# A change to a kernel

A Trainium2 kernel in Tile. Each change is traced through the code before it is run; then its result is given, and at the end why.

## The inputs

From the reference program:

~~~python
kernel_name = 'mk_adaln_ffn_d1_seqx_r2_f89b1b'
~~~

The reference program's inputs, by name, type and shape:

~~~text
x: float32 [8, 1024, 512]
cond_512: float32 [8, 256]
L0_cond_weight: float32 [512, 512]
L0_cond_bias: float32 [512]
L0_cond_affine_w: float32 [512, 256]
L0_cond_affine_b: float32 [512]
L0_ffn_router_w: float32 [64, 512]
L0_ffn_e_bias: float32 [64]
L0_ffn_gate_w: float32 [64, 512, 256]
L0_ffn_up_w: float32 [64, 512, 256]
L0_ffn_down_w: float32 [64, 256, 512]
L0_ffn_sh_gate_w: float32 [512, 1024]
L0_ffn_sh_up_w: float32 [512, 1024]
L0_ffn_sh_down_w: float32 [1024, 512]
~~~

## The kernel

This version passes the check below.

~~~python
from collections import deque
from contextlib import ExitStack
import concourse.bass as bass
import concourse.tile as tile
from concourse import mybir
from concourse._compat import with_exitstack
from concourse.masks import make_identity
F32 = mybir.dt.float32
F32R = mybir.dt.float32r
BF16 = mybir.dt.bfloat16
I32 = mybir.dt.int32
AF = mybir.ActivationFunctionType
ALU = mybir.AluOpType
AX = mybir.AxisListType
SYNC = mybir.DependencyInfo(mybir.DependencyClass.Sync, mybir.DependencyReason.DATA)
P = 128
C = 512
NB8 = 8
TOK = 8192
NG = 16
E = 64
H = 256
HS = 1024
CAP = TOK
SLOTS = 6
T_ALL = 576
T_STATIC = 528
BLOCK = 8
AHEAD = 5
@with_exitstack
def kernel_body(
    ctx: ExitStack,
    tc: tile.TileContext,
    x: bass.AP,
    cond_w: bass.AP,
    weight: bass.AP,
    bias: bass.AP,
    affine_w: bass.AP,
    affine_b: bass.AP,
    router_w: bass.AP,
    e_bias: bass.AP,
    gate_w: bass.AP,
    up_w: bass.AP,
    down_w: bass.AP,
    sh_gate_w: bass.AP,
    sh_up_w: bass.AP,
    sh_down_w: bass.AP,
    out: bass.AP,
):
    nc = tc.nc
    xf = x.rearrange("b l c -> (b l) c")
    EN = mybir.EngineType
    ordered = ExitStack()
    ordered.enter_context(tc.manual_schedule(engines={EN.PE, EN.Activation, EN.DVE, EN.SP}))
    dram = ctx.enter_context(tc.tile_pool(name="dram", bufs=1, space=bass.MemoryType.DRAM))
    wd = dram.tile([E, P, 6144], F32, name="wd")
    yd = dram.tile([TOK + P, C], F32, name="yd")
    tab = dram.tile([E * CAP + P, 2], I32, name="tab")
    const = ctx.enter_context(tc.tile_pool(name="const", bufs=1))
    psum = ctx.enter_context(tc.tile_pool(name="psum", bufs=1, space=bass.MemoryType.PSUM))
    def ps_gu(name):
        return psum.tile([P, 512], F32, tag="gu", bufs=2, name=name)
    def ps_dn(name):
        return psum.tile([P, 512], F32, tag="dn", bufs=4, name=name)
    def ps_tr(name):
        return psum.tile([P, 512], F32, tag="tr", bufs=1, name=name)
    def ps_rt(name):
        return psum.tile([P, 512], F32, tag="rt", bufs=1, name=name)
    idf = const.tile([P, P], F32, name="idf")
    make_identity(nc, idf)
    ones_bf = const.tile([P, P], BF16, name="ones_bf")
    nc.gpsimd.memset(ones_bf, 1.0)
    tri_bf = const.tile([P, P], BF16, name="tri_bf")
    nc.gpsimd.affine_select(
        tri_bf, ones_bf, pattern=[[1, P]], compare_op=ALU.is_gt, fill=0.0, base=0, channel_multiplier=-1
    )
    jmask = const.tile([P, 8, 8], F32, name="jmask")
    nc.gpsimd.memset(jmask, 0.0)
    for j in range(1, 8):
        nc.gpsimd.memset(jmask[:, j, 0:j], 1.0)
    base = const.tile([P, E], F32, name="base")
    base0 = const.tile([P, E], F32, name="base0")
    ebias = const.tile([P, E], F32, name="ebias")
    vals = const.tile([P, NG * 32, 2], I32, name="vals")
    posi = const.tile([P, NG * 32], I32, name="posi")
    low = const.tile([E, E], F32, name="low")
    onesf = const.tile([E, E], F32, name="onesf")
    nc.gpsimd.memset(onesf, 1.0)
    nc.gpsimd.affine_select(
        low, onesf, pattern=[[-1, E]], compare_op=ALU.is_gt, fill=0.0, base=0, channel_multiplier=1
    )
    eid64 = const.tile([E, 1], F32, name="eid64")
    nc.gpsimd.iota(eid64, pattern=[[0, 1]], base=-64 * 64, channel_multiplier=64, allow_small_or_imprecise_dtypes=True)
    wsp = ctx.enter_context(ExitStack())
    rpool = wsp.enter_context(tc.tile_pool(name="rpool", bufs=1))
    wpool = wsp.enter_context(tc.tile_pool(name="wpool", bufs=1))
    shp = wsp.enter_context(tc.tile_pool(name="shp", bufs=1))
    apool = wsp.enter_context(tc.tile_pool(name="apool", bufs=1))
    shw = {}
    def sh_load(j):
        gu = shp.tile([P, 2, 2, 512], F32R, name=f"shgu_{j}")
        for k, w_ in ((0, sh_gate_w), (1, sh_up_w)):
            rg = wpool.tile([P, 512], F32, tag="raw", bufs=3, name=f"shrg_{j}_{k}")
            nc.sync.dma_start(
                rg.rearrange("p (c f) -> p c f", c=4), w_[:, j * P : j * P + P].rearrange("(c p) f -> p c f", p=P)
            )
            nc.scalar.copy(gu[:, k, 0], rg)
            nc.vector.tensor_tensor(gu[:, k, 1], rg, gu[:, k, 0].bitcast(F32), ALU.subtract)
        rd = wpool.tile([P, 512], F32, tag="raw", bufs=3, name=f"shrd_{j}")
        nc.sync.dma_start(rd, sh_down_w[j * P : j * P + P, :])
        dn = shp.tile([P, 2, 512], F32R, name=f"shdn_{j}")
        nc.scalar.copy(dn[:, 0], rd)
        nc.vector.tensor_tensor(dn[:, 1], rd, dn[:, 0].bitcast(F32), ALU.subtract)
        shw[j] = (gu, dn)
    wth = apool.tile([P, 4, C], F32R, name="wth")
    wtl = apool.tile([P, 4, C], F32R, name="wtl")
    st = apool.tile([P, 4, NB8], F32, name="st")
    dt_ = apool.tile([P, 4, NB8], F32, name="dt_")
    bia = apool.tile([P, 4], F32, name="bia")
    rwt = apool.tile([P, 4, E], F32, name="rwt")
    xr = {}
    def x_load(g):
        xr[g] = []
        for t in range(4):
            v = apool.tile([P, C], F32, tag="xy", bufs=4, name=f"xr_{g}_{t}")
            r = g * 512 + t * P
            nc.sync.dma_start(v, xf[r : r + P, :])
            xr[g].append(v)
    aw = []
    for q in range(2):
        a_ = apool.tile([P, 2, 256], F32, tag="xb", bufs=3, name=f"aw_{q}")
        nc.sync.dma_start(a_, affine_w[q * 256 : q * 256 + 256, :].rearrange("(q p) d -> p q d", p=P))
        aw.append(a_)
    cw = apool.tile([NB8, 256], F32, tag="sg", name="cw")
    nc.sync.dma_start(cw, cond_w)
    ab = apool.tile([P, 4], F32, name="ab")
    nc.sync.dma_start(ab, affine_b.rearrange("(q p) -> p q", p=P))
    wr = []
    for q in range(4):
        a_ = apool.tile([P, C], F32, tag="yh", bufs=4, name=f"wr_{q}")
        nc.sync.dma_start(a_, weight[q * P : q * P + P, :])
        wr.append(a_)
    x_load(0)
    nc.sync.dma_start(bia, bias.rearrange("(q p) -> p q", p=P))
    rw = apool.tile([E, C], F32, tag="hh", bufs=2, name="rw")
    nc.sync.dma_start(rw, router_w)
    nc.sync.dma_start(ebias, e_bias.rearrange("(o e) -> o e", o=1).to_broadcast((P, E)))
    awt = [apool.tile([P, C], F32, tag="xb", bufs=3, name=f"awt_{d}") for d in range(2)]
    cwt = apool.tile([P, 2, NB8], F32, name="cwt")
    for d in range(2):
        pt = ps_gu(f"pawt_{d}")
        for q in range(4):
            nc.tensor.transpose(pt[:, q * P : q * P + P], aw[q // 2][:, q % 2, d * P : d * P + P], idf)
        nc.scalar.copy(awt[d], pt)
        pc = ps_rt(f"pcwt_{d}")
        nc.tensor.transpose(pc[:, :NB8], cw[:, d * P : d * P + P], idf[:NB8, :NB8])
        nc.vector.tensor_copy(cwt[:, d, :], pc[:, :NB8])
    pst = ps_rt("pst")
    for q in range(4):
        for d in range(2):
            nc.tensor.matmul(
                pst[:, q * NB8 : q * NB8 + NB8], awt[d][:, q * P : q * P + P], cwt[:, d, :], start=d == 0, stop=d == 1
            )
    for q in range(4):
        nc.vector.tensor_scalar(
            st[:, q, :], pst[:, q * NB8 : q * NB8 + NB8], 1.0 / 16.0, ab[:, q : q + 1], ALU.mult, ALU.add
        )
    s2 = apool.tile([P, 4, NB8], F32, name="s2")
    nc.vector.tensor_tensor(s2, st, st, ALU.mult)
    wt2 = [apool.tile([P, C], F32, tag="yl", bufs=4, name=f"wt2_{cc}") for cc in range(4)]
    for cc in range(4):
        pt = ps_dn(f"pwt_{cc}")
        for q in range(4):
            nc.tensor.transpose(pt[:, q * P : q * P + P], wr[q][:, cc * P : cc * P + P], idf)
        nc.scalar.copy(wth[:, cc, :], pt)
        nc.vector.tensor_tensor(wtl[:, cc, :], pt, wth[:, cc, :].bitcast(F32), ALU.subtract)
        nc.scalar.activation(wt2[cc], pt, AF.Square)
    xh = [None] * 4
    xl = [None] * 4
    def xt(g, cc):
        b = g // 2
        pt = ps_tr(f"xt_{g}_{cc}")
        for t in range(4):
            nc.tensor.transpose(pt[:, t * P : t * P + P], xr[g][t][:, cc * P : cc * P + P], idf)
        h_ = apool.tile([P, 512], F32R, tag="xh", bufs=4, name=f"xh_{g}_{cc}")
        l_ = apool.tile([P, 512], F32R, tag="xl", bufs=4, name=f"xl_{g}_{cc}")
        s = st[:, cc, b : b + 1]
        nc.scalar.activation(h_, pt, AF.Copy, scale=s)
        nc.vector.scalar_tensor_tensor(l_, pt, s, h_.bitcast(F32), ALU.mult, ALU.subtract)
        xh[cc], xl[cc] = h_, l_
    for cc in range(4):
        xt(0, cc)
    pd = ps_rt("pd")
    for q in range(4):
        for cc in range(4):
            nc.tensor.matmul(
                pd[:, q * NB8 : q * NB8 + NB8], wt2[cc][:, q * P : q * P + P], s2[:, cc, :], start=cc == 0, stop=cc == 3
            )
    dv = apool.tile([P, 32], F32, name="dv")
    nc.vector.tensor_scalar(dv, pd[:, :32], 1e-8, None, ALU.add)
    dq = apool.tile([P, 32], F32, name="dq")
    nc.scalar.activation(dq, dv, AF.Sqrt)
    d0 = apool.tile([P, 32], F32, name="d0")
    nc.vector.reciprocal(d0, dq)
    d1 = apool.tile([P, 32], F32, name="d1")
    nc.vector.tensor_tensor(d1, d0, d0, ALU.mult)
    nc.vector.tensor_tensor(d1, d1, dv, ALU.mult)
    nc.vector.tensor_scalar(d1, d1, -0.5, 1.5, ALU.mult, ALU.add)
    nc.vector.tensor_tensor(dt_.rearrange("p q b -> p (q b)"), d0, d1, ALU.mult)
    pr = ps_rt("pr")
    for cc in range(4):
        nc.tensor.transpose(pr[:, cc * E : cc * E + E], rw[:, cc * P : cc * P + P], idf[:E, :E])
    nc.vector.tensor_copy(rwt.rearrange("p c e -> p (c e)"), pr[:, : 4 * E])
    unit_raw = {}
    def unit_load(u):
        e, k = divmod(u, 6)
        raw = wpool.tile([P, 512], F32, tag="raw", bufs=3, name=f"raw_{u}")
        if k < 4:
            nc.sync.dma_start(raw[:, 0:H], gate_w[e, k * P : k * P + P, :])
            nc.sync.dma_start(raw[:, H : 2 * H], up_w[e, k * P : k * P + P, :])
        else:
            nc.sync.dma_start(raw, down_w[e, (k - 4) * P : (k - 4) * P + P, :])
        unit_raw[u] = raw
    def unit_split(u):
        raw = unit_raw.pop(u)
        sp_ = wpool.tile([P, 2, 512], F32R, tag="split", bufs=3, name=f"split_{u}")
        nc.scalar.copy(sp_[:, 0, :], raw)
        nc.vector.tensor_tensor(sp_[:, 1, :], raw, sp_[:, 0, :].bitcast(F32), ALU.subtract)
        return sp_
    n_units = 6 * E
    ustate = {"load": 0, "split": 0, "store": None, "acc": 0.0}
    def unit_step():
        if ustate["split"] >= n_units and ustate["store"] is None:
            return
        if ustate["store"] is not None:
            u, sp_ = ustate["store"]
            e, k = divmod(u, 6)
            nc.sync.dma_start(wd[e, :, k * 1024 : k * 1024 + 1024], sp_.rearrange("p b f -> p (b f)").bitcast(F32))
            ustate["store"] = None
        if ustate["split"] < ustate["load"]:
            u = ustate["split"]
            ustate["store"] = (u, unit_split(u))
            ustate["split"] += 1
        while ustate["load"] < min(n_units, ustate["split"] + 3):
            unit_load(ustate["load"])
            ustate["load"] += 1
    routing = deque()
    rate = [0.0]
    def advance():
        if routing:
            try:
                next(routing[0])
            except StopIteration:
                routing.popleft()
    def fill(n=1):
        for _ in range(n):
            advance()
        ustate["acc"] += rate[0]
        while ustate["acc"] >= 1.0:
            ustate["acc"] -= 1.0
            unit_step()
    scatters = []
    def route(g, lg):
        sc = rpool.tile([P, 256], F32, tag="sc", name=f"sc_{g}")
        nc.scalar.activation(sc, lg[:, :256], AF.Sigmoid)
        sb = rpool.tile([P, 256], F32, tag="r1", name=f"sb_{g}")
        nc.vector.tensor_tensor(
            sb.rearrange("p (t e) -> p t e", t=4),
            sc.rearrange("p (t e) -> p t e", t=4),
            ebias.unsqueeze(1).to_broadcast((P, 4, E)),
            ALU.add,
        )
        yield
        v = sb.rearrange("p (g i) -> p g i", i=8)
        h1 = rpool.tile([P, 32, 4], F32, tag="r2", name=f"h1_{g}")
        l1 = rpool.tile([P, 32, 4], F32, tag="r3", name=f"l1_{g}")
        nc.vector.tensor_tensor(h1, v[:, :, 0:4], v[:, :, 4:8], ALU.max)
        nc.vector.tensor_tensor(l1, v[:, :, 0:4], v[:, :, 4:8], ALU.min)
        h2 = rpool.tile([P, 32, 2], F32, tag="h2", name=f"h2_{g}")
        m2 = rpool.tile([P, 32, 2], F32, tag="m2", name=f"m2_{g}")
        l2 = rpool.tile([P, 32, 2], F32, tag="l2", name=f"l2_{g}")
        nc.vector.tensor_tensor(h2, h1[:, :, 0:2], h1[:, :, 2:4], ALU.max)
        nc.vector.tensor_tensor(m2, h1[:, :, 0:2], h1[:, :, 2:4], ALU.min)
        nc.vector.tensor_tensor(l2, l1[:, :, 0:2], l1[:, :, 2:4], ALU.max)
        nc.vector.tensor_tensor(l2, l2, m2, ALU.max)
        yield
        h3 = rpool.tile([P, 32, 1], F32, tag="h3", name=f"h3_{g}")
        m3 = rpool.tile([P, 32, 1], F32, tag="m3", name=f"m3_{g}")
        l3 = rpool.tile([P, 32, 1], F32, tag="l3", name=f"l3_{g}")
        nc.vector.tensor_tensor(h3, h2[:, :, 0:1], h2[:, :, 1:2], ALU.max)
        nc.vector.tensor_tensor(m3, h2[:, :, 0:1], h2[:, :, 1:2], ALU.min)
        nc.vector.tensor_tensor(l3, l2[:, :, 0:1], l2[:, :, 1:2], ALU.max)
        nc.vector.tensor_tensor(l3, l3, m3, ALU.max)
        gs = rpool.tile([P, 4, 8], F32, tag="gs", name=f"gs_{g}")
        nc.vector.tensor_tensor(gs.rearrange("p t i -> p (t i)"), h3.rearrange("p g o -> p (g o)"), l3.rearrange("p g o -> p (g o)"), ALU.add)
        yield
        gi = gs.unsqueeze(2).to_broadcast((P, 4, 8, 8))
        gj = gs.unsqueeze(3).to_broadcast((P, 4, 8, 8))
        gt = rpool.tile([P, 4, 8, 8], F32, tag="r2", name=f"gt_{g}")
        ge = rpool.tile([P, 4, 8, 8], F32, tag="r3", name=f"ge_{g}")
        nc.vector.tensor_tensor(gt, gi, gj, ALU.is_gt)
        nc.vector.tensor_tensor(ge, gi, gj, ALU.is_ge)
        yield
        nc.vector.tensor_tensor(
            ge.rearrange("p t j i -> p t (j i)"),
            ge.rearrange("p t j i -> p t (j i)"),
            jmask.rearrange("p j i -> p (j i)").unsqueeze(1).to_broadcast((P, 4, 64)),
            ALU.mult,
        )
        nc.vector.tensor_tensor(
            gt.rearrange("p t j i -> p (t j i)"), gt.rearrange("p t j i -> p (t j i)"), ge.rearrange("p t j i -> p (t j i)"), ALU.max
        )
        yield
        cnt = rpool.tile([P, 32], F32, tag="cnt", name=f"cnt_{g}")
        nc.vector.tensor_reduce(cnt, gt.rearrange("p t j i -> p (t j) i"), AX.X, ALU.add)
        pen = rpool.tile([P, 32], F32, tag="pen", name=f"pen_{g}")
        nc.vector.tensor_scalar(pen, cnt, 3.5, -1.0e30, ALU.is_gt, ALU.mult)
        msk = rpool.tile([P, 256], F32, tag="r3", name=f"msk_{g}")
        nc.vector.tensor_tensor(
            msk.rearrange("p (g i) -> p g i", i=8), v, pen.unsqueeze(2).to_broadcast((P, 32, 8)), ALU.add
        )
        yield
        mx = rpool.tile([P, 32], F32, tag="mx", name=f"mx_{g}")
        mr = rpool.tile([P, 256], F32, tag="r2", name=f"mr_{g}")
        for t in range(4):
            nc.vector.max(mx[:, t * 8 : t * 8 + 8], msk[:, t * E : t * E + E])
            if t == 1:
                yield
        for t in range(4):
            nc.vector.match_replace(mr[:, t * E : t * E + E], mx[:, t * 8 : t * 8 + 8], msk[:, t * E : t * E + E], -3.0e38)
            if t % 2 == 1:
                yield
        sel = rpool.tile([P, 256], BF16, tag="sel", name=f"sel_{g}")
        nc.vector.tensor_tensor(sel, mr, msk, ALU.is_lt)
        yield
        yield
        rk = ps_rt(f"rk_{g}")
        for t in range(4):
            for s in range(t + 1):
                nc.tensor.matmul(
                    rk[:, t * E : t * E + E],
                    tri_bf if s == t else ones_bf,
                    sel[:, s * E : s * E + E],
                    start=s == 0,
                    stop=s == t,
                )
        for s in range(4):
            nc.tensor.matmul(rk[:, 256 : 256 + E], ones_bf, sel[:, s * E : s * E + E], start=s == 0, stop=s == 3)
        yield
        pos = rpool.tile([P, 256], F32, tag="r1", name=f"pos_{g}")
        nc.vector.tensor_tensor(
            pos.rearrange("p (t e) -> p t e", t=4),
            rk[:, :256].rearrange("p (t e) -> p t e", t=4),
            base.unsqueeze(1).to_broadcast((P, 4, E)),
            ALU.add,
        )
        nc.vector.tensor_tensor(base, rk[:, 256 : 256 + E], base, ALU.add)
        nc.vector.tensor_tensor(pos, pos, sel, ALU.mult)
        yield
        p8 = rpool.tile([P, 32], F32, tag="p8", name=f"p8_{g}")
        for t in range(4):
            nc.vector.max(p8[:, t * 8 : t * 8 + 8], pos[:, t * E : t * E + E])
            if t == 1:
                yield
        nc.vector.tensor_scalar(posi[:, g * 32 : g * 32 + 32], p8, -1.0, None, ALU.add)
        w8 = rpool.tile([P, 32], F32, tag="w8", name=f"w8_{g}")
        jk = rpool.tile([P, E], F32, tag="jk", name=f"jk_{g}")
        for t in range(4):
            for k in range(8):
                i = t * 8 + k
                nc.vector.scalar_tensor_tensor(
                    jk, pos[:, t * E : t * E + E], p8[:, i : i + 1], sc[:, t * E : t * E + E], ALU.is_equal, ALU.mult, accum_out=w8[:, i : i + 1]
                )
                if k % 4 == 3:
                    yield
        den = rpool.tile([P, 4], F32, tag="den", name=f"den_{g}")
        nc.vector.tensor_reduce(den, w8.rearrange("p (t k) -> p t k", t=4), AX.X, ALU.add)
        nc.vector.tensor_scalar(den, den, 1e-20, None, ALU.add)
        nc.vector.reciprocal(den, den)
        nc.vector.tensor_tensor(
            vals[:, g * 32 : g * 32 + 32, 1].bitcast(F32).rearrange("p (t k) -> p t k", t=4),
            w8.rearrange("p (t k) -> p t k", t=4),
            den.unsqueeze(2).to_broadcast((P, 4, 8)),
            ALU.mult,
        )
        for i in range(g * 32, g * 32 + 32):
            d = nc.gpsimd.indirect_dma_start(
                tab[:, :], bass.IndirectOffsetOnAxis(ap=posi[:, i : i + 1], axis=0), vals[:, i, :], None
            )
            if scatters:
                tc.declare_no_dep(d.ins, group="tab", reason="every position is written once")
            tc.add_to_no_dep_group("tab", d.ins)
            scatters.append(d.ins)
    def cond(g):
        yts, yhs, yls = [], [], []
        b = g // 2
        for oc in range(4):
            p_ = ps_gu(f"cond_{g}_{oc}")
            n = 0
            for a_, b_ in ((wth, xh), (wtl, xh), (wth, xl)):
                for cc in range(4):
                    nc.tensor.matmul(p_, a_[:, cc, oc * P : oc * P + P], b_[cc], start=n == 0, stop=n == 11)
                    n += 1
            yt = apool.tile([P, 512], F32, tag="xy", bufs=4, name=f"yt_{g}_{oc}")
            nc.scalar.activation(yt, p_, AF.Identity, bias=bia[:, oc : oc + 1], scale=dt_[:, oc, b : b + 1])
            nc.vector.tensor_scalar(yt, yt, 256.0, -256.0, ALU.min, ALU.max)
            yh = apool.tile([P, 512], F32R, tag="yh", bufs=4, name=f"yh_{g}_{oc}")
            yl = apool.tile([P, 512], F32R, tag="yl", bufs=4, name=f"yl_{g}_{oc}")
            nc.scalar.copy(yh, yt)
            nc.vector.tensor_tensor(yl, yt, yh.bitcast(F32), ALU.subtract)
            yts.append(yt)
            yhs.append(yh)
            yls.append(yl)
            if oc < 3:
                fill()
        return yts, yhs, yls
    def rows(g, t, yts, lg):
        pt = ps_tr(f"yr_{g}_{t}")
        for oc in range(4):
            nc.tensor.transpose(pt[:, oc * P : oc * P + P], yts[oc][:, t * P : t * P + P], idf)
        for oc in range(4):
            nc.tensor.matmul(
                lg[:, t * E : t * E + E], yts[oc][:, t * P : t * P + P], rwt[:, oc, :], start=oc == 0, stop=oc == 3
            )
        yr = apool.tile([P, 512], F32, tag="yr", bufs=2, name=f"yr_{g}_{t}")
        nc.scalar.copy(yr, pt)
        r = g * 512 + t * P
        nc.sync.dma_start(yd[r : r + P, :], yr)
    def gu_half(g, j, half, yh, yl):
        gu = shw[j][0]
        p_ = ps_gu(f"gu_{g}_{j}_{half}")
        n = 0
        for b_, m_ in ((0, yh), (1, yh), (0, yl)):
            for cc in range(4):
                nc.tensor.matmul(p_, gu[:, half, b_, cc * P : cc * P + P], m_[cc], start=n == 0, stop=n == 11)
                n += 1
        return p_
    def hidden(g, j, pg, pu):
        sg = apool.tile([P, 512], F32, tag="sg", name=f"sg_{g}_{j}")
        nc.scalar.activation(sg, pg, AF.Silu)
        nc.vector.tensor_tensor(sg, sg, pu, ALU.mult)
        hh = apool.tile([P, 512], F32R, tag="hh", bufs=2, name=f"hh_{g}_{j}")
        hl = apool.tile([P, 512], F32R, tag="hl", bufs=2, name=f"hl_{g}_{j}")
        nc.scalar.copy(hh, sg)
        nc.vector.tensor_tensor(hl, sg, hh.bitcast(F32), ALU.subtract)
        return hh, hl
    def sh_down(j, pd_, hh, hl):
        dn = shw[j][1]
        for t in range(4):
            for n, (a_, b_) in enumerate(((hh, 0), (hh, 1), (hl, 0))):
                nc.tensor.matmul(
                    pd_[t], a_[:, t * P : t * P + P], dn[:, b_, :], start=j == 0 and n == 0, stop=j == 7 and n == 2
                )
    xbs = {}
    def xb_load(g, t):
        r = g * 512 + t * P
        xb = apool.tile([P, 512], F32, tag="xb", bufs=3, name=f"xb_{g}_{t}")
        nc.sync.dma_start(xb, xf[r : r + P, :])
        xbs[g, t] = xb
    def shared_out(g, pd_):
        for t in range(4):
            r = g * 512 + t * P
            xb = xbs.pop((g, t))
            nc.vector.tensor_tensor(xb, pd_[t], xb, ALU.add)
            nc.sync.dma_start(out[r : r + P, :], xb)
            if t == 0:
                xb_load(g, 3)
    iot = apool.tile([P, E], I32, name="iot")
    nc.gpsimd.iota(iot, pattern=[[CAP, E]], base=1, channel_multiplier=0)
    nc.vector.tensor_copy(base, iot)
    nc.vector.tensor_copy(base0, iot)
    tokid = apool.tile([P, NG * 4, 8], I32, tag="hh", bufs=2, name="tokid")
    nc.gpsimd.iota(tokid, pattern=[[P, NG * 4], [0, 8]], base=0, channel_multiplier=1)
    nc.vector.tensor_copy(vals[:, :, 0], tokid.rearrange("p a k -> p (a k)"))
    zrow = apool.tile([P, C], F32, tag="sg", name="zrow")
    nc.vector.memset(zrow, 0.0)
    padrow = apool.tile([P, P, 2], I32, tag="hh", bufs=2, name="padrow")
    nc.vector.memset(padrow, 0)
    padid = apool.tile([P, P], I32, tag="hl", bufs=2, name="padid")
    nc.gpsimd.iota(padid, pattern=[[1, P]], base=TOK, channel_multiplier=0)
    nc.vector.tensor_copy(padrow[:, :, 0], padid)
    for j in range(8):
        sh_load(j)
    nc.sync.dma_start(yd[TOK : TOK + P, :], zrow)
    nc.sync.dma_start(out[TOK : TOK + P, :], zrow)
    nc.sync.dma_start(
        tab[0 : E * CAP, :].rearrange("(p a j) s -> p a (j s)", p=P, j=P),
        padrow.rearrange("p j s -> p (j s)").unsqueeze(1).to_broadcast((P, 32, 2 * P)),
    )
    nc.sync.dma_start(
        tab[E * CAP :, :].rearrange("(o j) s -> o (j s)", o=1), padrow[0:1].rearrange("p j s -> p (j s)")
    )
    ys = cond(0)
    rate[0] = 1.22
    for g in range(NG):
        yts, yhs, yls = ys
        lg = ps_rt(f"lg_{g}")
        pd_ = None
        hs = None
        for j in range(8):
            pg = gu_half(g, j, 0, yhs, yls)
            if j < 2:
                rows(g, 2 * j, yts, lg)
            fill()
            pu = gu_half(g, j, 1, yhs, yls)
            if j < 2:
                rows(g, 2 * j + 1, yts, lg)
            if j == 1:
                routing.append(route(g, lg))
                if g + 1 < NG:
                    x_load(g + 1)
            if j > 0:
                if pd_ is None:
                    pd_ = [ps_dn(f"dn_{g}_{t}") for t in range(4)]
                sh_down(j - 1, pd_, *hs)
            hs = hidden(g, j, pg, pu)
            if j == 5:
                for t in range(3):
                    xb_load(g, t)
            fill(2)
            if g + 1 < NG and 3 <= j < 7:
                xt(g + 1, j - 3)
        if g + 1 < NG:
            while routing:
                advance()
            ys = cond(g + 1)
        sh_down(7, pd_, *hs)
        shared_out(g, pd_)
    while routing:
        fill()
    while ustate["split"] < n_units or ustate["store"] is not None:
        unit_step()
    wsp.close()
    metpool = ctx.enter_context(tc.tile_pool(name="metpool", bufs=1))
    met = metpool.tile([1, 4, T_ALL], I32, name="met")
    metp = metpool.tile([1, T_ALL], I32, name="metp")
    ntot = metpool.tile([1, 1], I32, name="ntot")
    with tc.tile_pool(name="mpool", bufs=1) as mp:
        def mt(shape, name, dt=F32):
            return mp.tile(shape, dt, name=name)
        irow = mt([E, T_ALL], "irow")
        nc.gpsimd.iota(irow, pattern=[[1, T_ALL]], base=0, channel_multiplier=0, allow_small_or_imprecise_dtypes=True)
        cf = mt([P, E], "cf")
        nc.vector.tensor_tensor(cf, base, base0, ALU.subtract)
        ci = mt([P, E], "ci", I32)
        nc.vector.tensor_scalar(ci, cf, float(P - 1), None, ALU.add)
        cs = mt([P, E], "cs", I32)
        nc.vector.tensor_scalar(cs, ci, 7, None, ALU.arith_shift_right)
        nt = mt([P, E], "nt")
        nc.vector.tensor_copy(nt, cs)
        total = mt([P, 1], "total")
        nc.vector.tensor_reduce(total, nt, AX.X, ALU.add)
        nc.vector.tensor_copy(ntot, total[0:1])
        ntr = nt[0:E, :]
        pc = ps_tr("pntc")
        nc.tensor.transpose(pc[0:E, :P], nt, idf)
        ntc = mt([E, 1], "ntc")
        nc.vector.tensor_copy(ntc, pc[0:E, 0:1])
        ne = mt([E, E], "ne")
        m_ = mt([E, 1], "m_")
        nc.vector.tensor_scalar(ne, ntr, 0.5, None, ALU.is_gt)
        nc.vector.tensor_reduce(m_, ne, AX.X, ALU.add)
        c1 = mt([E, E], "c1")
        nc.vector.tensor_scalar(c1, ntr, ntc, None, ALU.is_gt)
        c2 = mt([E, E], "c2")
        nc.vector.scalar_tensor_tensor(c2, ntr, ntc, low, ALU.is_equal, ALU.mult)
        nc.vector.tensor_tensor(c1, c1, c2, ALU.add)
        rk = mt([E, 1], "rk")
        nc.vector.tensor_reduce(rk, c1, AX.X, ALU.add)
        up_ = mt([E, 1], "up_")
        nc.vector.tensor_scalar(up_, rk, 2.0, None, ALU.mult)
        dn_ = mt([E, 1], "dn_")
        nc.vector.tensor_scalar(dn_, m_, 2.0, -1.0, ALU.mult, ALU.add)
        nc.vector.tensor_tensor(dn_, dn_, up_, ALU.subtract)
        pz = mt([E, 1], "pz")
        nc.vector.tensor_tensor(pz, up_, dn_, ALU.min)
        dg = mt([E, E], "dg")
        nc.vector.tensor_scalar(dg, idf[0:E, 0:E], pz, None, ALU.mult)
        pp = ps_rt("ppos")
        nc.tensor.matmul(pp[0:E, 0:E], onesf, dg, start=True, stop=True)
        sta = mt([E, 1], "sta")
        nc.vector.scalar_tensor_tensor(c2, pp[0:E, 0:E], pz, ntr, ALU.is_lt, ALU.mult, accum_out=sta)
        end = mt([E, 1], "end")
        nc.vector.tensor_tensor(end, sta, ntc, ALU.add)
        nz = mt([E, 1], "nz")
        nc.vector.tensor_scalar(nz, ntc, 0.5, None, ALU.is_gt)
        pq = mt([E, 1], "pq", I32)
        nc.vector.tensor_scalar(pq, pz, 43.0, None, ALU.mult)
        nc.vector.tensor_scalar(pq, pq, 8, None, ALU.arith_shift_right)
        slot = mt([E, 1], "slot")
        nc.vector.scalar_tensor_tensor(slot, pq, float(-SLOTS), pz, ALU.mult, ALU.add)
        cols = mt([E, 4], "cols")
        nc.vector.tensor_tensor(cols[:, 0:1], eid64, sta, ALU.subtract)
        nc.vector.tensor_scalar(cols[:, 1:2], eid64, 1.0 / 64.0, 64.0, ALU.mult, ALU.add)
        nc.vector.tensor_copy(cols[:, 2:3], slot)
        nc.vector.memset(cols[:, 3:4], 1.0)
        ind = mt([E, T_ALL], "ind")
        nc.vector.tensor_scalar(ind, irow, sta, None, ALU.is_ge)
        nc.vector.scalar_tensor_tensor(ind, irow, end, ind, ALU.is_lt, ALU.mult)
        fst = mt([E, T_ALL], "fst")
        nc.vector.tensor_scalar(fst, irow, sta, nz, ALU.is_equal, ALU.mult)
        iv = mt([1, T_ALL], "iv")
        for a0, a1 in ((0, 512), (512, T_ALL)):
            n = a1 - a0
            pv = ps_gu(f"pv_{a0}")
            nc.tensor.matmul(pv[0:1, :n], cols[:, 3:4], ind[:, a0:a1], start=True, stop=True)
            nc.vector.tensor_tensor(iv[:, a0:a1], pv[0:1, :n], irow[0:1, a0:a1], ALU.mult)
            po_ = ps_gu(f"pof_{a0}")
            nc.tensor.matmul(po_[0:1, :n], cols[:, 0:1], ind[:, a0:a1], start=True, stop=True)
            nc.vector.tensor_tensor(iv[:, a0:a1], po_[0:1, :n], iv[:, a0:a1], ALU.add)
            nc.vector.tensor_scalar(met[:, 0, a0:a1], iv[:, a0:a1], float(E * CAP // P), float(P), ALU.add, ALU.mult)
            pe = ps_dn(f"pe_{a0}")
            nc.tensor.matmul(pe[0:1, :n], cols[:, 1:2], ind[:, a0:a1], start=True, stop=True)
            nc.scalar.copy(met[:, 1, a0:a1], pe[0:1, :n])
            pl = ps_dn(f"pl_{a0}")
            nc.tensor.matmul(pl[0:1, :n], cols[:, 2:3], ind[:, a0:a1], start=True, stop=True)
            nc.scalar.copy(met[:, 2, a0:a1], pl[0:1, :n])
            nc.vector.tensor_copy(metp[:, a0:a1], pl[0:1, :n])
            pf = ps_dn(f"pf_{a0}")
            nc.tensor.matmul(pf[0:1, :n], cols[:, 3:4], fst[:, a0:a1], start=True, stop=True)
            nc.scalar.copy(met[:, 3, a0:a1], pf[0:1, :n])
    mainp = ctx.enter_context(tc.tile_pool(name="mainp", bufs=1))
    wsl = mainp.tile([P, SLOTS, 6144], F32R, name="wsl")
    first_idx = [True]
    def routed(t0, t1, tag, relax):
        s_ = {}
        done = {}
        def wload(i):
            e = nc.sync.value_load(met[0:1, 1, i : i + 1], min_val=0, max_val=E - 1)
            s = nc.sync.value_load(met[0:1, 2, i : i + 1], min_val=0, max_val=SLOTS - 1)
            f = nc.sync.value_load(met[0:1, 3, i : i + 1], min_val=0, max_val=1)
            d = nc.sync.dma_start(
                wsl[:, bass.ds(s, 1), :].bitcast(F32), wd[bass.ds(e, 1)].rearrange("o p f -> p o f"), cond=f
            )
            s_[i]["w"] = d.ins
            if relax:
                keep = []
                if i - SLOTS >= t0:
                    tc.add_manual_dep(d.ins, done[i - SLOTS].name, SYNC, reason="slot is free")
                    keep = [done[i - SLOTS]]
                if done:
                    tc.declare_no_dep(d.ins, group=tag + "m", keep=keep, reason="another slot")
                if i > t0:
                    tc.declare_no_dep(d.ins, group=tag + "w", reason="another slot")
                tc.add_to_no_dep_group(tag + "w", d.ins)
        def gather(i):
            off = nc.sync.value_load(met[0:1, 0, i : i + 1], min_val=0, max_val=E * CAP)
            ix = mainp.tile([P, 2], I32, tag="ix", bufs=8, name=f"ix_{i}")
            d = nc.sync.dma_start(ix, tab[bass.ds(off, P), :])
            if first_idx[0]:
                first_idx[0] = False
                for sc_ in scatters:
                    tc.add_manual_dep(d.ins, sc_.name, SYNC, reason="positions are written")
            xg = mainp.tile([P, C], F32, tag="xg", bufs=AHEAD + 1, name=f"xg_{i}")
            nc.gpsimd.indirect_dma_start(xg, None, yd[:, :], bass.IndirectOffsetOnAxis(ap=ix[:, 0:1], axis=0))
            s_[i] = {"ix": ix, "xg": xg}
        def turn(i):
            xg = s_[i]["xg"]
            pt = ps_tr(f"pt_{i}")
            for c in range(4):
                nc.tensor.transpose(pt[:, c * P : c * P + P], xg[:, c * P : c * P + P], idf)
            h_ = mainp.tile([P, 512], F32R, tag="gxh", bufs=2, name=f"gxh_{i}")
            l_ = mainp.tile([P, 512], F32R, tag="gxl", bufs=2, name=f"gxl_{i}")
            nc.scalar.copy(h_, pt)
            nc.vector.tensor_tensor(l_, pt, h_.bitcast(F32), ALU.subtract)
            s_[i]["x"] = (h_, l_)
        def up(i):
            h_, l_ = s_[i]["x"]
            sl = nc.tensor.value_load(metp[0:1, i : i + 1], min_val=0, max_val=SLOTS - 1)
            s_[i]["sl"] = sl
            mms = s_[i]["mm"] = []
            p_ = ps_gu(f"pg_{i}")
            n = 0
            for a_, b_ in ((h_, 0), (h_, 1), (l_, 0)):
                for c in range(4):
                    o = c * 1024 + b_ * 512
                    mms.append(
                        nc.tensor.matmul(
                            p_,
                            a_[:, c * P : c * P + P],
                            wsl[:, bass.ds(sl, 1), o : o + 512].rearrange("p o f -> p (o f)"),
                            start=n == 0,
                            stop=n == 11,
                        ).ins
                    )
                    n += 1
            sg = mainp.tile([P, H], F32, tag="gsg", bufs=2, name=f"gsg_{i}")
            nc.scalar.activation(sg, p_[:, 0:H], AF.Silu)
            hf = mainp.tile([P, H], F32, tag="ghf", bufs=2, name=f"ghf_{i}")
            nc.vector.tensor_tensor(hf, sg, p_[:, H : 2 * H], ALU.mult)
            s_[i]["h"] = hf
        def turn_h(i):
            hf = s_[i]["h"]
            pt = ps_rt(f"ph_{i}")
            for c in range(2):
                nc.tensor.transpose(pt[:, c * P : c * P + P], hf[:, c * P : c * P + P], idf)
            h_ = mainp.tile([P, H], F32R, tag="ghh", bufs=2, name=f"ghh_{i}")
            l_ = mainp.tile([P, H], F32R, tag="ghl", bufs=2, name=f"ghl_{i}")
            nc.scalar.copy(h_, pt[:, :H])
            nc.vector.tensor_tensor(l_, pt[:, :H], h_.bitcast(F32), ALU.subtract)
            s_[i]["hs"] = (h_, l_)
        def down(i):
            h_, l_ = s_[i]["hs"]
            sl = s_[i]["sl"]
            mms = s_[i]["mm"]
            p_ = ps_dn(f"po_{i}")
            n = 0
            for a_, b_ in ((h_, 0), (h_, 1), (l_, 0)):
                for c in range(2):
                    o = 4096 + c * 1024 + b_ * 512
                    mms.append(
                        nc.tensor.matmul(
                            p_,
                            a_[:, c * P : c * P + P],
                            wsl[:, bass.ds(sl, 1), o : o + 512].rearrange("p o f -> p (o f)"),
                            start=n == 0,
                            stop=n == 5,
                        ).ins
                    )
                    n += 1
            if relax:
                for q, m in enumerate(mms):
                    tc.add_to_no_dep_group(tag + "m", m)
                    if q == 0:
                        tc.add_manual_dep(m, s_[i]["w"].name, SYNC, reason="weights")
                    tc.declare_no_dep(m, group=tag + "w", keep=[s_[i]["w"]] if q == 0 else [], reason="another slot")
                done[i] = mms[-1]
            ix = s_[i]["ix"]
            o_ = mainp.tile([P, C], F32, tag="go", bufs=3, name=f"go_{i}")
            nc.scalar.activation(o_, p_, AF.Copy, scale=ix[:, 1:2].bitcast(F32))
            nc.gpsimd.indirect_dma_start(
                out[:, :], bass.IndirectOffsetOnAxis(ap=ix[:, 0:1], axis=0), o_, None, compute_op=ALU.add
            )
        for i in range(t0 - AHEAD, t1 + 1):
            if t0 <= i + AHEAD < t1:
                gather(i + AHEAD)
            if t0 <= i + SLOTS - 2 < t1:
                wload(i + SLOTS - 2)
            if i == t0 - 1:
                turn(t0)
            if t0 <= i < t1:
                up(i)
                if i + 1 < t1:
                    turn(i + 1)
            if t0 <= i - 1:
                down(i - 1)
            if t0 <= i < t1:
                turn_h(i)
    ordered.close()
    ctx.enter_context(tc.manual_schedule())
    routed(0, T_STATIC, "r", True)
    n_tiles = nc.values_load(ntot[0:1, 0:1], min_val=0, max_val=T_ALL)
    with ExitStack() as nest:
        for t in range(T_STATIC, T_ALL, BLOCK):
            nest.enter_context(tc.If(n_tiles > t))
            routed(t, t + BLOCK, f"b{t}", False)
_INS = [
    "x",
    "cond_512",
    "L0_cond_weight",
    "L0_cond_bias",
    "L0_cond_affine_w",
    "L0_cond_affine_b",
    "L0_ffn_router_w",
    "L0_ffn_e_bias",
    "L0_ffn_gate_w",
    "L0_ffn_up_w",
    "L0_ffn_down_w",
    "L0_ffn_sh_gate_w",
    "L0_ffn_sh_up_w",
    "L0_ffn_sh_down_w",
]
def kernel(**inputs):
    import numpy as _np
    import concourse.bacc as _bacc
    import concourse.tile as _tile
    from concourse import mybir as _mybir
    from concourse.bass_utils import run_bass_kernel_spmd as _run
    nc = _bacc.Bacc("TRN2", target_bir_lowering=False, num_devices=1)
    arrays, args = {}, []
    for name in _INS:
        a = _np.ascontiguousarray(inputs[name])
        arrays[f"in_{name}_dram"] = a
        args.append(nc.dram_tensor(f"in_{name}_dram", a.shape, _mybir.dt.from_np(a.dtype), kind="ExternalInput").ap())
    args.append(nc.dram_tensor("out_0_dram", (TOK + P, C), F32, kind="ExternalOutput").ap())
    with _tile.TileContext(nc) as tc:
        kernel_body(tc, *args)
    r = _run(nc, [arrays], core_ids=[0])
    return r.results[0]["out_0_dram"][:TOK].reshape(inputs["x"].shape)
~~~

## The check

Each version is built for the chip and then run in the instruction-level simulator with its race detector on. The run must end, and the outputs must be finite and agree with the reference within bounds. A version can fail by a data race, a semaphore race, a deadlock, NaN or inf, wrong values, a read of memory that it has not written, or a refusal by the build. The simulator fills memory that was never written with NaN and refuses most reads of bytes that still belong to an earlier tile. Tile gives a tile its slot at its first write; tiles of one tag take their slots in the order in which the code first writes them, while other ready work may be reordered; a deadlock over slots is found when the kernel is built.

## Change 1, to the kernel above

~~~diff
--- before.py
+++ after.py
@@ -24,7 +24,7 @@
 CAP = TOK
 SLOTS = 6
 T_ALL = 576
-T_STATIC = 528
+T_STATIC = 529
 BLOCK = 8
 AHEAD = 5
 @with_exitstack
@@ -177,9 +177,9 @@
         nc.scalar.activation(wt2[cc], pt, AF.Square)
     xh = [None] * 4
     xl = [None] * 4
-    def xt(g, cc):
+    def xt(g, cc, bank):
         b = g // 2
-        pt = ps_tr(f"xt_{g}_{cc}")
+        pt = bank(f"xt_{g}_{cc}")
         for t in range(4):
             nc.tensor.transpose(pt[:, t * P : t * P + P], xr[g][t][:, cc * P : cc * P + P], idf)
         h_ = apool.tile([P, 512], F32R, tag="xh", bufs=4, name=f"xh_{g}_{cc}")
@@ -188,8 +188,8 @@
         nc.scalar.activation(h_, pt, AF.Copy, scale=s)
         nc.vector.scalar_tensor_tensor(l_, pt, s, h_.bitcast(F32), ALU.mult, ALU.subtract)
         xh[cc], xl[cc] = h_, l_
-    for cc in range(4):
-        xt(0, cc)
+    for cc, bank in enumerate((ps_gu, ps_gu, ps_tr, ps_rt)):
+        xt(0, cc, bank)
     pd = ps_rt("pd")
     for q in range(4):
         for cc in range(4):
@@ -252,8 +252,9 @@
                 next(routing[0])
             except StopIteration:
                 routing.popleft()
+    speed = [1]
     def fill(n=1):
-        for _ in range(n):
+        for _ in range(n * speed[0]):
             advance()
         ustate["acc"] += rate[0]
         while ustate["acc"] >= 1.0:
@@ -363,13 +364,13 @@
             if t == 1:
                 yield
         nc.vector.tensor_scalar(posi[:, g * 32 : g * 32 + 32], p8, -1.0, None, ALU.add)
+        jk = rpool.tile([P, 256], F32, tag="r2", name=f"jk_{g}")
         w8 = rpool.tile([P, 32], F32, tag="w8", name=f"w8_{g}")
-        jk = rpool.tile([P, E], F32, tag="jk", name=f"jk_{g}")
         for t in range(4):
             for k in range(8):
                 i = t * 8 + k
                 nc.vector.scalar_tensor_tensor(
-                    jk, pos[:, t * E : t * E + E], p8[:, i : i + 1], sc[:, t * E : t * E + E], ALU.is_equal, ALU.mult, accum_out=w8[:, i : i + 1]
+                    jk[:, k % 4 * E : k % 4 * E + E], pos[:, t * E : t * E + E], p8[:, i : i + 1], sc[:, t * E : t * E + E], ALU.is_equal, ALU.mult, accum_out=w8[:, i : i + 1]
                 )
                 if k % 4 == 3:
                     yield
@@ -454,7 +455,10 @@
     xbs = {}
     def xb_load(g, t):
         r = g * 512 + t * P
-        xb = apool.tile([P, 512], F32, tag="xb", bufs=3, name=f"xb_{g}_{t}")
+        if t == 0:
+            xb = apool.tile([P, 512], F32, tag="yr", bufs=2, name=f"xb_{g}_{t}")
+        else:
+            xb = apool.tile([P, 512], F32, tag="xb", bufs=3, name=f"xb_{g}_{t}")
         nc.sync.dma_start(xb, xf[r : r + P, :])
         xbs[g, t] = xb
     def shared_out(g, pd_):
@@ -463,8 +467,23 @@
             xb = xbs.pop((g, t))
             nc.vector.tensor_tensor(xb, pd_[t], xb, ALU.add)
             nc.sync.dma_start(out[r : r + P, :], xb)
-            if t == 0:
-                xb_load(g, 3)
+    def tables():
+        zrow = apool.tile([P, C], F32, tag="xh", bufs=4, name="zrow")
+        nc.vector.memset(zrow, 0.0)
+        padrow = apool.tile([P, P, 2], I32, tag="xh", bufs=4, name="padrow")
+        nc.vector.memset(padrow, 0)
+        padid = apool.tile([P, P], I32, tag="xh", bufs=4, name="padid")
+        nc.gpsimd.iota(padid, pattern=[[1, P]], base=TOK, channel_multiplier=0)
+        nc.vector.tensor_copy(padrow[:, :, 0], padid)
+        nc.sync.dma_start(yd[TOK : TOK + P, :], zrow)
+        nc.sync.dma_start(out[TOK : TOK + P, :], zrow)
+        nc.sync.dma_start(
+            tab[0 : E * CAP, :].rearrange("(p a j) s -> p a (j s)", p=P, j=P),
+            padrow.rearrange("p j s -> p (j s)").unsqueeze(1).to_broadcast((P, 32, 2 * P)),
+        )
+        nc.sync.dma_start(
+            tab[E * CAP :, :].rearrange("(o j) s -> o (j s)", o=1), padrow[0:1].rearrange("p j s -> p (j s)")
+        )
     iot = apool.tile([P, E], I32, name="iot")
     nc.gpsimd.iota(iot, pattern=[[CAP, E]], base=1, channel_multiplier=0)
     nc.vector.tensor_copy(base, iot)
@@ -472,26 +491,9 @@
     tokid = apool.tile([P, NG * 4, 8], I32, tag="hh", bufs=2, name="tokid")
     nc.gpsimd.iota(tokid, pattern=[[P, NG * 4], [0, 8]], base=0, channel_multiplier=1)
     nc.vector.tensor_copy(vals[:, :, 0], tokid.rearrange("p a k -> p (a k)"))
-    zrow = apool.tile([P, C], F32, tag="sg", name="zrow")
-    nc.vector.memset(zrow, 0.0)
-    padrow = apool.tile([P, P, 2], I32, tag="hh", bufs=2, name="padrow")
-    nc.vector.memset(padrow, 0)
-    padid = apool.tile([P, P], I32, tag="hl", bufs=2, name="padid")
-    nc.gpsimd.iota(padid, pattern=[[1, P]], base=TOK, channel_multiplier=0)
-    nc.vector.tensor_copy(padrow[:, :, 0], padid)
-    for j in range(8):
-        sh_load(j)
-    nc.sync.dma_start(yd[TOK : TOK + P, :], zrow)
-    nc.sync.dma_start(out[TOK : TOK + P, :], zrow)
-    nc.sync.dma_start(
-        tab[0 : E * CAP, :].rearrange("(p a j) s -> p a (j s)", p=P, j=P),
-        padrow.rearrange("p j s -> p (j s)").unsqueeze(1).to_broadcast((P, 32, 2 * P)),
-    )
-    nc.sync.dma_start(
-        tab[E * CAP :, :].rearrange("(o j) s -> o (j s)", o=1), padrow[0:1].rearrange("p j s -> p (j s)")
-    )
+    sh_load(0)
+    sh_load(1)
     ys = cond(0)
-    rate[0] = 1.22
     for g in range(NG):
         yts, yhs, yls = ys
         lg = ps_rt(f"lg_{g}")
@@ -507,6 +509,8 @@
                 rows(g, 2 * j + 1, yts, lg)
             if j == 1:
                 routing.append(route(g, lg))
+                if g == NG - 1:
+                    speed[0] = 3
                 if g + 1 < NG:
                     x_load(g + 1)
             if j > 0:
@@ -514,12 +518,18 @@
                     pd_ = [ps_dn(f"dn_{g}_{t}") for t in range(4)]
                 sh_down(j - 1, pd_, *hs)
             hs = hidden(g, j, pg, pu)
+            if g == 0 and j < 6:
+                sh_load(j + 2)
+            if g == 0 and j == 2:
+                tables()
+            if g == 0 and j == 6:
+                rate[0] = 1.45
             if j == 5:
-                for t in range(3):
+                for t in range(4):
                     xb_load(g, t)
             fill(2)
             if g + 1 < NG and 3 <= j < 7:
-                xt(g + 1, j - 3)
+                xt(g + 1, j - 3, ps_tr)
         if g + 1 < NG:
             while routing:
                 advance()
@@ -753,7 +763,7 @@
     with ExitStack() as nest:
         for t in range(T_STATIC, T_ALL, BLOCK):
             nest.enter_context(tc.If(n_tiles > t))
-            routed(t, t + BLOCK, f"b{t}", False)
+            routed(t, min(t + BLOCK, T_ALL), f"b{t}", False)
 _INS = [
     "x",
     "cond_512",
~~~

### Trace

1. The hunks, in order.
 - `T_STATIC` 528 to 529: trip counts of `routed`.
 - `xt` takes `bank`; group 0 uses `ps_gu, ps_gu, ps_tr, ps_rt`.
 - `speed` multiplies the advances in `fill`.
 - `jk` becomes [P,256] in tag `r2`, written in 64-column slices.
 - `xb_load` with t==0 takes tag `yr`.
 - `shared_out` no longer loads t=3; `tables()` holds the pad writes, with `zrow`, `padrow`, `padid` in tag `xh`.
 - `sh_load(0)` and `sh_load(1)` stay ahead of `cond(0)`; the other six move into group 0.
 - `speed[0] = 3` in the last group.
 - In group 0: `sh_load(j + 2)`, `tables()` at j==2, rate 1.45 at j==6; four `xb_load` calls at j==5; later `xt` calls pass `ps_tr`.
 - The block end becomes `min(t + BLOCK, T_ALL)`.

2. T_STATIC. `range(529, 576, 8)` gives 529, 537, 545, 553, 561, 569. The last block is 569 to min(577, 576) = 576, seven tiles. Does any index pass 575? `gather` and `wload` are guarded by `< t1`, and `met` has 576 columns, so no. Is a tile dropped? Static covers 0..528; the first block runs when `n_tiles > 529`, exactly when tile 529 exists. A dead static tile has `ind` zero: offset (0+4096)*128 = 524288 = E*CAP, the pad rows, slot 0, and a false load condition. Slot 0 was filled by the first expert. The 128 pad entries carry weight 0 and row 8192 and up. Closed.

3. Slots of `wsl` at the odd boundary. `wload(i)` waits on `done[i - 6]`. At a first tile i of sorted position p, the slot was last held by p-6, with five experts of at least one tile between, so its last tile is at most i-6. That holds at 528 too. In the blocks `relax` is false, so ordinary dependencies remain. Closed.

4. Group 0 transposes. `gu` has two buffers: `pawt_0`, `pawt_1`, then `xt_0_0`, `xt_0_1`, then `cond_0_0`. The `pawt` tiles were read by `nc.scalar.copy(awt[d], pt)` earlier. `rt` has one: `pst`, read by four `tensor_scalar` calls before; then `xt_0_3`; then `pd`. Does anything still need `pst` after `xt_0_3`? No; `st` is already in SBUF. Both readers of `xt_0_3` (the activation and the `scalar_tensor_tensor`) come before `pd`. Old bits in the bank matter little: the transposes cover all 512 columns, and each `pd` group starts with `start=cc == 0` and finishes before the next, which the PSUM page of the Trainium skill says clears the accumulate bits. ScalarE and VectorE reading the one bank are tracked by the tile dependencies. Closed.

5. `jk` in `r2`. The users of `r2` in one route are `h1`, `gt`, `mr`, `jk`. Is `mr` read after `jk` is written? Its last read is `nc.vector.tensor_tensor(sel, mr, msk, ALU.is_lt)`, long before. Slices run k%4 = 0..3: columns 0:64 to 192:256, inside 256. The rewrite at k=4 is tracked by the tile dependencies, and the result is never read; `w8` takes the sums. Next group's `h1` comes only after `while routing: advance()` has finished the route. The tag's size was already 1024 bytes through `gt`, so space shrinks by the old `jk`. Closed.

6. `speed`. In group 15 the route is appended after `rows(15, 3)`, so all four slices of `lg` are written in code before its sigmoid. Three advances in a row emit the same sequence closer together. The `rk` matmuls wait for `sel`, emitted earlier on VectorE; `rk` needs the `rt` slot of `lg`, whose only reader is the sigmoid already emitted. No later instruction is needed to free it. An empty deque makes `advance` do nothing. Closed.

7. Can `xb_g_0` in `yr` deadlock? `yr` has two buffers; `yr_g_0..3` are stored by SP at j=0 and 1. At j=5 `xb_g_0` takes a slot freed by such a store. It is held through `cond(g+1)` until the store in `shared_out(g)`, and the next `yr` write is in `rows(g+1, 0)`, after that. So every release is earlier in program order. The other three take the three `xb` slots; `awt` held two, last read by `pst`. `xbs.pop` finds t=0..3, all loaded at j=5. Closed.

8. Moved `sh_load`. `gu_half(0, j)` reads `shw[j]`: 0 and 1 exist at the start, 2 is made at j=0, 7 at j=5; `sh_down(j-1)` needs less. `raw` has three slots, shared with `unit_load`; units start only with the rate at j==6, and each raw tile's two readers follow its load in the code. SP may wait on those readers, which wait only on earlier loads. No cycle.

9. `tables()` in `xh`. `xh_0_0..3` fill all four slots; their last readers are the matmuls of `cond(0)`, emitted before. `zrow`, `padrow`, `padid` take three of those slots. `xt(1, 0)` at j=3 and its followers wait at most on the SP stores emitted at j=2. GpSimd's iota of `padid` needs a freed slot, and the copy into `padrow` follows it. Each of the three is at most 2048 bytes, the tag's size. The memset and iota write SBUF, legal for their engines.

10. Is the pad table still ahead of the scatters? Route 0 is appended at j=1: two advances there, one in j=2 before `tables()`. After three steps the code is at about the group-score stage; the indirect writes come after all yields, over twenty. So the pad DMAs are traced first. The first scatter has `scatters` empty and so keeps its dependency on them; later ones drop only the group `tab`, whose members are scatters. Could a later one overtake the first on GpSimd? Those of route 0 become ready by the same `posi` and `vals` writes, several j-turns after the pad DMA, and those of later routes by later writes. Closed on the printed lines.

11. The zero rows. `yd[TOK:]` and `out[TOK:]` are written at j=2 of group 0, well before `routed` gathers or accumulates, and those accesses span the whole tensors, so they depend on the stores. The old `hh`, `hl` and `sg` users vanish; `tokid` remains ahead of `hh_0_0`. All 384 units still finish: the final loop runs until `split` reaches `n_units` and the last store is out.

12. No fault was found. The riskiest access is the pad write of `tab` now inside group 0 against the scatters; the first scatter's kept dependency and its place many yields later close it. Next is `xb_g_0` in `yr`, closed by `shared_out(g)` preceding `rows(g+1, 0)`. The forecast is a pass.

Verdict before the run: it passes the check (chance of passing: 88 in 100).

### Result

The version passed the check.

## Why change 1 passed

A near version deadlocked:

~~~text
DeadlockException: Deadlock detected!
Tile padid_966 (needed by I-967, InstIota from kernel.py::476) is waiting for a slot of tag 'xh' of pool 'apool' (bufs=4); all of that tag's slots are held by padrow_964, xh_1_0_734, xh_1_1_806, xh_1_2_904.
Tile cond_1_0_1183 (needed by I-1184, InstMatmult from kernel.py::403) is waiting for a slot of tag 'gu' of pool 'psum' (bufs=2); all of that tag's slots are held by gu_0_7_0_999, gu_0_7_1_1022.
If the tiles on a line above must be live at the same time, raise bufs= for their tag or give some of them another tag.
  line 795, in kernel: with _tile.TileContext(nc) as tc:
~~~

From that version to this one:

~~~diff
--- before.py
+++ after.py
@@ -521,6 +521,7 @@
             if g == 0 and j < 6:
                 sh_load(j + 2)
+            if g == 0 and j == 2:
+                tables()
             if g == 0 and j == 6:
-                tables()
                 rate[0] = 1.45
             if j == 5:
~~~

`tables()` puts `zrow`, `padrow` and `padid` into tag `xh` (`bufs=4`). `padrow` cannot be released before `nc.vector.tensor_copy(padrow[:, :, 0], padid)` and the two stores to `tab` after it, so `padrow` and `padid` must be live together.

`if g == 0 and j == 2: tables()` provides the room. The four `xh_0_*` tiles are last read by the matmuls of `cond(0)`, already emitted, and `xt(1, 0)` comes only at j=3. The pad tiles therefore need three of four slots, and no later instruction is needed to free one.

The near version calls `tables()` at j==6. By then `xt(1, 0)`, `xt(1, 1)` and `xt(1, 2)` are emitted, and their tiles wait for `cond(1)`. One slot remains: `zrow` uses it and its stores free it, `padrow` takes it, and `padid` finds none. The message names exactly this: `padid_966` waits, with the slots held by `padrow_964` and the three `xh_1_*` tiles.

The `gu` line is likely a consequence: with VectorE and ScalarE in written order, `hidden(0, 7)` stands behind the blocked copy and `xt(1, 3)`, so the two `gu_0_7_*` tiles stay held.

The deciding rule, in the check's text and the message, is that a slot is given at first write and a cycle over slots ends the build.

On a chip. No chip run of this version is shown, and a pass in the simulator leaves that open.

The trace in hindsight. Step 9 decided it: the `xh_0_*` readers precede `tables()`, three of four slots are used, and `xt(1, 0)` follows at j=3.

Step 8, "which wait only on earlier loads", is false: ScalarE and VectorE are in `manual_schedule`, so from `sh_load(2)` on, the copies also stand behind earlier `hidden` work, which waits on matmuls. That work is earlier in the code, so no cycle forms.

Step 6, "Three advances in a row", holds for `fill()`; `fill(2)` makes six at speed 3.

Step 12 ranks the `tab` pad write as riskiest; the near run shows the `xh` slots were the tighter place.

The pass settles, for the build, the `yr` slot held across `cond(g+1)` and, for the simulator, the pad stores against the scatters.

To carry over. When scratch tiles are moved into a tag shared with a pipelined tile, count at the exact call site how many slots are held by tiles whose last readers come later, and how many scratch tiles must be live together.
